# A change to a kernel

A Trainium2 kernel in Tile for eight cores. Each change is traced through the code before it is run; then its result is given, and at the end why.

## The inputs

From the reference program:

~~~python
kernel_name = 'mk_audio_tower_d1_tok_audfeat1024_r4_9bf7d6'
~~~

The reference program's inputs, by name, type and shape, before any split over the cores:

~~~text
x: bfloat16 [16, 256, 256]
L0_tok_W: bfloat16 [512, 256]
L0_tok_b: bfloat16 [256]
L0_attn_Wq: bfloat16 [1024, 256]
L0_attn_Wk: bfloat16 [1024, 256]
L0_attn_Wv: bfloat16 [1024, 256]
L0_attn_Wo: bfloat16 [256, 1024]
L0_attn_bo: bfloat16 [256]
L0_ffn_router_w: bfloat16 [256, 8]
L0_ffn_w1: bfloat16 [8, 256, 256]
L0_ffn_w2: bfloat16 [8, 256, 256]
L0_ffn_shared_gate_up: bfloat16 [256, 512]
L0_ffn_shared_down: bfloat16 [256, 256]
L0_ffn_shared_gate_w: bfloat16 [256, 1]
~~~

## The kernel

This version passes the check below.

~~~python
import concourse.bass as bass
from concourse import mybir
from concourse.masks import make_identity
F32 = mybir.dt.float32
BF16 = mybir.dt.bfloat16
ACT = mybir.ActivationFunctionType
ALU = mybir.AluOpType
AX = mybir.AxisListType
def input_shard_spec():
    return {"x": (("core_a", "core_b", "hbm"), None, None)}
def kernel(tc, ins, outs):
    nc = tc.nc
    out = outs[0]
    x = ins["x"]
    P = 128
    import contextlib
    st = contextlib.ExitStack()
    with st:
        cp = st.enter_context(tc.sbuf_pool(name="const", bufs=1))
        wk = st.enter_context(tc.sbuf_pool(name="work", bufs=3))
        pS = st.enter_context(tc.psum_pool(name="psS", bufs=2))
        pM = st.enter_context(tc.psum_pool(name="psM", bufs=4))
        x_sb = cp.tile([P, 4, 256], BF16, name="x_sb")
        nc.sync.dma_start(out=x_sb[:], in_=x.rearrange("b (t p) d -> p (b t) d", p=P))
        tw = cp.tile([P, 4, 256], BF16, name="tw")
        nc.scalar.dma_start(out=tw[:], in_=ins["L0_tok_W"].rearrange("(k p) e -> p k e", p=P))
        tb = cp.tile([1, 256], BF16, name="tb")
        nc.scalar.dma_start(out=tb[:], in_=ins["L0_tok_b"][None, :])
        wn = {}
        for w in ("Wq", "Wk", "Wv"):
            wn[w] = cp.tile([P, 8, 256], BF16, name=w + "n")
            nc.sync.dma_start(out=wn[w][:], in_=ins["L0_attn_" + w].rearrange("(m p) d -> p m d", p=P))
        won = cp.tile([P, 2, 1024], BF16, name="won")
        nc.sync.dma_start(out=won[:], in_=ins["L0_attn_Wo"].rearrange("(m p) d -> p m d", p=P))
        bo = cp.tile([1, 256], BF16, name="bo")
        nc.sync.dma_start(out=bo[:], in_=ins["L0_attn_bo"][None, :])
        rw = cp.tile([P, 2, 9], BF16, name="rw")
        nc.sync.dma_start(out=rw[:, :, 0:8], in_=ins["L0_ffn_router_w"].rearrange("(k p) e -> p k e", p=P))
        nc.sync.dma_start(out=rw[:, :, 8:9], in_=ins["L0_ffn_shared_gate_w"].rearrange("(k p) e -> p k e", p=P))
        w1 = cp.tile([P, 8, 2, 256], BF16, name="w1")
        w2 = cp.tile([P, 8, 2, 256], BF16, name="w2")
        for h in range(2):
            nc.sync.dma_start(out=w1[:, 4 * h:4 * h + 4], in_=ins["L0_ffn_w1"][4 * h:4 * h + 4].rearrange("e (k p) f -> p e k f", p=P))
            nc.sync.dma_start(out=w2[:, 4 * h:4 * h + 4], in_=ins["L0_ffn_w2"][4 * h:4 * h + 4].rearrange("e (k p) f -> p e k f", p=P))
        sgu = cp.tile([P, 2, 512], BF16, name="sgu")
        nc.sync.dma_start(out=sgu[:], in_=ins["L0_ffn_shared_gate_up"].rearrange("(k p) f -> p k f", p=P))
        sd = cp.tile([P, 2, 256], BF16, name="sd")
        nc.sync.dma_start(out=sd[:], in_=ins["L0_ffn_shared_down"].rearrange("(k p) f -> p k f", p=P))
        ident = cp.tile([P, P], BF16, name="ident")
        make_identity(nc, ident[:])
        ones = cp.tile([1, P], BF16, name="ones")
        nc.vector.memset(ones[:], 1.0)
        nhalf = cp.tile([P, 1], F32, name="nhalf")
        nc.vector.memset(nhalf[:], -0.5)
        def mm(o, l, r, s, e, **kw):
            nc.tensor.matmul(o, l, r, start=s, stop=e, **kw)
        xT = cp.tile([P, 2, 512], BF16, name="xT")
        pt = pM.tile([P, 2, 512], BF16, name="pt", tag="mm")
        for t in range(4):
            for k in range(2):
                nc.tensor.transpose(pt[:, k, t * P:(t + 1) * P], x_sb[:, t, k * P:(k + 1) * P], ident[:])
        nc.vector.tensor_copy(xT[:], pt[:])
        pr = pM.tile([2, 256], F32, name="pr", tag="mm")
        for k in range(2):
            mm(pr[:], xT[:, k, 0:512:256], tw[:, 2 + k, :], k == 0, False)
        mm(pr[:], ones[:, 0:2], tb[:], False, True)
        r_sb = cp.tile([2, 256], BF16, name="r_sb")
        nc.vector.tensor_copy(r_sb[:], pr[:])
        h = cp.tile([P, 4, 256], F32, name="h")
        for t2 in range(2):
            pp = pM.tile([P, 2, 256], F32, name="pp", tag="mm")
            for j in range(2):
                t = 2 * t2 + j
                for k in range(2):
                    mm(pp[:, j, :], xT[:, k, t * P:(t + 1) * P], tw[:, k, :], k == 0, False)
                mm(pp[:, j, :], ident[0:2, t2:t2 + 1].to_broadcast([2, P]), r_sb[:], False, True)
            nc.scalar.activation(h[:, 2 * t2:2 * t2 + 2, :], pp[:], ACT.Gelu)
        def layernorm_T(src, name):
            dstT = cp.tile([P, 2, 512], BF16, name=name + "T")
            ptl = pM.tile([P, 2, 512], BF16, name="pt", tag="mm")
            for t in range(4):
                stt = wk.tile([P, 6], F32, name="stt")
                mv = wk.tile([P, 2], F32, name="mv")
                rs = wk.tile([P, 1], F32, name="rs")
                xn = wk.tile([P, 256], BF16, name="xn")
                nc.vector.bn_stats(stt[:], src[:, t, :])
                nc.vector.bn_aggr(mv[:], stt[:])
                nc.gpsimd.tensor_scalar_add(mv[:, 1:2], mv[:, 1:2], 1e-5)
                nc.gpsimd.tensor_tensor(rs[:], mv[:, 1:2], nhalf[:], op=ALU.pow)
                nc.vector.tensor_scalar(xn[:], src[:, t, :], mv[:, 0:1], rs[:], op0=ALU.subtract, op1=ALU.mult)
                for k in range(2):
                    nc.tensor.transpose(ptl[:, k, t * P:(t + 1) * P], xn[:, k * P:(k + 1) * P], ident[:])
            nc.vector.tensor_copy(dstT[:], ptl[:])
            return dstT
        wT = {}
        for w in ("Wq", "Wk", "Wv"):
            wT[w] = cp.tile([P, 2, 1024], BF16, name=w + "T")
            for k in range(2):
                ptw = pM.tile([P, 1024], BF16, name="pt", tag="mm")
                for m in range(8):
                    nc.tensor.transpose(ptw[:, m * P:(m + 1) * P], wn[w][:, m, k * P:(k + 1) * P], ident[:])
                if k == 0:
                    nc.vector.tensor_copy(wT[w][:, k, :], ptw[:])
                else:
                    nc.scalar.copy(wT[w][:, k, :], ptw[:])
        woT = cp.tile([P, 8, 256], BF16, name="woT")
        for g in range(2):
            ptw = pM.tile([P, 4, 256], BF16, name="pt", tag="mm")
            for kk in range(4):
                for m in range(2):
                    nc.tensor.transpose(ptw[:, kk, m * P:(m + 1) * P], won[:, m, (4 * g + kk) * P:(4 * g + kk + 1) * P], ident[:])
            if g == 0:
                nc.vector.tensor_copy(woT[:, 0:4, :], ptw[:])
            else:
                nc.scalar.copy(woT[:, 4:8, :], ptw[:])
        xnT = layernorm_T(h, "xn")
        V = cp.tile([P, 4, 16, 65], BF16, name="V")
        nc.gpsimd.memset(V[:, :, :, 64:65], 1.0)
        for n in range(2):
            for t in range(4):
                pv = pM.tile([P, 8, 64], F32, name="pv", tag="mm")
                for k in range(2):
                    mm(pv[:], xnT[:, k, t * P:(t + 1) * P], wT["Wv"][:, k, n * 512:(n + 1) * 512], k == 0, k == 1)
                nc.vector.tensor_copy(V[:, t, 8 * n:8 * n + 8, 0:64], pv[:])
                if t % 2 == 0:
                    nc.gpsimd.memset(V[0:1, t, 8 * n:8 * n + 8, :], 0.0)
        QT = cp.tile([P, 8, 512], BF16, name="QT")
        KT = cp.tile([P, 8, 512], BF16, name="KT")
        oS = cp.tile([P, 4, 1024], BF16, name="oS")
        oT = cp.tile([P, 8, 512], BF16, name="oT")
        for p in range(8):
            for w, dst in (("Wq", QT), ("Wk", KT)):
                pq = pM.tile([P, 512], F32, name="pq", tag="mm")
                for k in range(2):
                    mm(pq[:], wT[w][:, k, p * P:(p + 1) * P], xnT[:, k, :], k == 0, k == 1)
                nc.vector.tensor_copy(dst[:, p, :], pq[:])
            for b in range(2):
                ps = pS.tile([P, 2, 2, 256], F32, name="ps", tag="s")
                for kt in range(2):
                    for hh in range(2):
                        c0 = b * 256 + kt * P
                        mm(ps[:, hh, kt, :], KT[64 * hh:64 * hh + 64, p, c0:c0 + P], QT[64 * hh:64 * hh + 64, p, b * 256:(b + 1) * 256], True, True)
                pe = wk.tile([P, 2, 2, 256], BF16, name="pe")
                nc.scalar.activation(pe[:], ps[:], ACT.Exp, scale=0.125)
                po = pM.tile([P, 2, 2, 65], F32, name="po", tag="mm")
                for qt in range(2):
                    for hh in range(2):
                        for kt in range(2):
                            mm(po[:, qt, hh, :], pe[:, hh, kt, qt * P:(qt + 1) * P], V[:, 2 * b + kt, 2 * p + hh, :], kt == 0, kt == 1)
                rc = wk.tile([P, 2, 2, 1], F32, name="rc")
                nc.vector.reciprocal(rc[:], po[:, :, :, 64:65])
                ov = oS[:, 2 * b:2 * b + 2, p * P:(p + 1) * P].rearrange("p t (h d) -> p t h d", h=2)
                nc.vector.tensor_tensor(ov, po[:, :, :, 0:64], rc[:].to_broadcast([P, 2, 2, 64]), op=ALU.mult)
            pto = pM.tile([P, 512], BF16, name="pto", tag="mm")
            for t in range(4):
                nc.tensor.transpose(pto[:, t * P:(t + 1) * P], oS[:, t, p * P:(p + 1) * P], ident[:])
            nc.vector.tensor_copy(oT[:, p, :], pto[:])
        h2 = cp.tile([P, 4, 256], F32, name="h2")
        for t in range(4):
            py = pM.tile([P, 256], F32, name="py", tag="mm")
            mm(py[:], ones[:], bo[:], True, False)
            for p in range(8):
                mm(py[:], oT[:, p, t * P:(t + 1) * P], woT[:, p, :], False, p == 7)
            nc.vector.tensor_tensor(h2[:, t, :], py[:], h[:, t, :], op=ALU.add)
        xn2T = layernorm_T(h2, "xn2")
        pl = pM.tile([P, 4, 9], F32, name="pl", tag="mm")
        for t in range(4):
            for k in range(2):
                mm(pl[:, t, :], xn2T[:, k, t * P:(t + 1) * P], rw[:, k, :], k == 0, k == 1)
        lg = cp.tile([P, 4, 9], F32, name="lg")
        nc.vector.tensor_copy(lg[:], pl[:])
        top = cp.tile([P, 4, 8], F32, name="top")
        ex = cp.tile([P, 4, 8], F32, name="ex")
        comb = cp.tile([P, 4, 9], F32, name="comb")
        combb = cp.tile([P, 4, 9], BF16, name="combb")
        sm = cp.tile([P, 4], F32, name="sm")
        rsm = cp.tile([P, 4], F32, name="rsm")
        for t in range(4):
            nc.vector.max(out=top[:, t, :], in_=lg[:, t, 0:8])
        nc.vector.tensor_tensor(ex[:], lg[:, :, 0:8], top[:, :, 0:1].to_broadcast([P, 4, 8]), op=ALU.subtract)
        nc.scalar.activation(ex[:], ex[:], ACT.Exp)
        nc.scalar.activation(comb[:, :, 8:9], lg[:, :, 8:9], ACT.Tanh, scale=0.5)
        nc.vector.reduce_sum(sm[:], ex[:], axis=AX.X)
        nc.vector.reciprocal(rsm[:], sm[:])
        nc.vector.tensor_tensor(comb[:, :, 0:8], lg[:, :, 0:8], top[:, :, 1:2].to_broadcast([P, 4, 8]), op=ALU.is_ge)
        nc.vector.tensor_tensor(ex[:], ex[:], rsm[:].unsqueeze(2).to_broadcast([P, 4, 8]), op=ALU.mult)
        nc.vector.tensor_tensor(combb[:, :, 0:8], comb[:, :, 0:8], ex[:], op=ALU.mult)
        nc.vector.tensor_scalar(combb[:, :, 8:9], comb[:, :, 8:9], 0.5, 0.5, op0=ALU.mult, op1=ALU.add)
        cb = cp.tile([P, 9, 512], BF16, name="cb")
        for e in range(9):
            pc = pM.tile([P, 512], BF16, name="pc", tag="mm")
            for t in range(4):
                nc.tensor.transpose(pc[:, t * P:(t + 1) * P], combb[:, t, e:e + 1].to_broadcast([P, P]), ident[:])
            nc.vector.tensor_copy(cb[:, e, :], pc[:])
        py2 = pS.tile([P, 4, 256], F32, name="py2", tag="s")
        first = [True, True]
        for e in range(9):
            for f in range(2):
                ph = pM.tile([P, 512], F32, name="ph", tag="mm")
                for k in range(2):
                    lw = w1[:, e, k, f * P:(f + 1) * P] if e < 8 else sgu[:, k, f * P:(f + 1) * P]
                    mm(ph[:], lw, xn2T[:, k, :], k == 0, k == 1)
                hs = wk.tile([P, 512], BF16, name="hs")
                nc.scalar.activation(hs[:], ph[:], ACT.Silu)
                if e == 8:
                    pu = pM.tile([P, 512], F32, name="pu", tag="mm")
                    for k in range(2):
                        mm(pu[:], sgu[:, k, 256 + f * P:256 + (f + 1) * P], xn2T[:, k, :], k == 0, k == 1)
                    hu = wk.tile([P, 512], BF16, name="hu")
                    nc.vector.tensor_tensor(hu[:], pu[:], hs[:], op=ALU.mult)
                    hs = hu
                hc = wk.tile([P, 512], BF16, name="hc")
                nc.vector.tensor_tensor(hc[:], hs[:], cb[:, e, :], op=ALU.mult)
                for t in range(4):
                    r2 = w2[:, e, f, :] if e < 8 else sd[:, f, :]
                    mm(py2[:, t, :], hc[:, t * P:(t + 1) * P], r2, first[t // 2] and t % 2 == 0, e == 8 and f == 1, skip_group_check=True)
                first = [False, False]
        mine = cp.tile([P, 4, 256], BF16, name="mine")
        nc.vector.tensor_tensor(mine[:], py2[:], h2[:], op=ALU.add)
        every = cp.tile([P, 8, 4, 256], BF16, name="every")
        with tc.collective(replica_groups=[list(range(8))], shared_outs=[every[:]], sems=1) as cc:
            (recv,) = cc.sems
            inc = cc.remote_dma_broadcast_einops(every[:].rearrange("p r t d -> p r (t d)"), mine[:].rearrange("p t d -> p (t d)"), remote_sem=recv, repeat="R p f -> S p R f")
            cc.wait_inc(recv, inc, acquire=[every[:]])
        ev = every[:].rearrange("p r (b t) d -> p (r b) t d", t=2)
        ot = out.rearrange("b n d -> n b d")
        nc.sync.dma_start(out=ot[127:255], in_=ev[:, :, 1, :])
        nc.sync.dma_start(out=ot[15:127], in_=ev[16:128, :, 0, :])
        nc.scalar.dma_start(out=ot[0:15], in_=ev[1:16, :, 0, :])
~~~

## The check

Each version is built for the chip and then run in the instruction-level simulator with its race detector on. The run must end, and the outputs must be finite and agree with the reference within bounds. A version can fail by a data race, a semaphore race, a deadlock, NaN or inf, wrong values, a read of memory that it has not written, or a refusal by the build. The simulator fills memory that was never written with NaN and refuses most reads of bytes that still belong to an earlier tile. Tile gives a tile its slot at its first write; tiles of one tag take their slots in the order in which the code first writes them, while other ready work may be reordered; a deadlock over slots is found when the kernel is built. The race detector takes semaphore waits and drains, with what follows from them, as order. Queue order serves between TensorE's matmuls and transposes, except in the row-tile case below; on another engine it does not order a compute instruction's write after an earlier compute instruction's read, whatever the distance. It also counts as data races, when nothing orders them, two engines on one PSUM bank and 32-partition quadrant, reads included; two matmuls from different row tiles of one tiling mode into one bank and quadrant; and two Pool instructions in which different Q7 cores both read or both write the same 16 partitions, the cores being counted from each operand's start partition. A wait on an engine's compute instruction covers its earlier compute instructions. Most reads of SBUF or PSUM bytes last written under another tensor's name are refused, padding included.

## Change 1, to the kernel above

~~~diff
--- before.py
+++ after.py
@@ -1,229 +1,340 @@
+import contextlib
 import concourse.bass as bass
 from concourse import mybir
+from concourse.libnrt import PhysicalAddress, get_dma_mask_from_physical, logical_to_physical_core_id
 from concourse.masks import make_identity
 F32 = mybir.dt.float32
 BF16 = mybir.dt.bfloat16
+U32 = mybir.dt.uint32
 ACT = mybir.ActivationFunctionType
 ALU = mybir.AluOpType
 AX = mybir.AxisListType
+P = 128
 def input_shard_spec():
     return {"x": (("core_a", "core_b", "hbm"), None, None)}
 def kernel(tc, ins, outs):
     nc = tc.nc
     out = outs[0]
     x = ins["x"]
-    P = 128
-    import contextlib
-    st = contextlib.ExitStack()
-    with st:
+    with contextlib.ExitStack() as st:
         cp = st.enter_context(tc.sbuf_pool(name="const", bufs=1))
         wk = st.enter_context(tc.sbuf_pool(name="work", bufs=3))
+        dr = st.enter_context(tc.tile_pool(name="dr", bufs=1, space=bass.MemoryType.DRAM))
         pS = st.enter_context(tc.psum_pool(name="psS", bufs=2))
         pM = st.enter_context(tc.psum_pool(name="psM", bufs=4))
         x_sb = cp.tile([P, 4, 256], BF16, name="x_sb")
-        nc.sync.dma_start(out=x_sb[:], in_=x.rearrange("b (t p) d -> p (b t) d", p=P))
         tw = cp.tile([P, 4, 256], BF16, name="tw")
+        xr = x.rearrange("b (t p) d -> p (b t) d", p=P)
+        nc.sync.dma_start(out=x_sb[:, 0:2, :], in_=xr[:, 0:2, :])
         nc.scalar.dma_start(out=tw[:], in_=ins["L0_tok_W"].rearrange("(k p) e -> p k e", p=P))
-        tb = cp.tile([1, 256], BF16, name="tb")
-        nc.scalar.dma_start(out=tb[:], in_=ins["L0_tok_b"][None, :])
+        nc.sync.dma_start(out=x_sb[:, 2:4, :], in_=xr[:, 2:4, :])
+        tb = cp.tile([P, 256], BF16, name="tb")
+        nc.scalar.dma_start(out=tb[:], in_=ins["L0_tok_b"][None, :].to_broadcast([P, 256]))
         wn = {}
         for w in ("Wq", "Wk", "Wv"):
             wn[w] = cp.tile([P, 8, 256], BF16, name=w + "n")
             nc.sync.dma_start(out=wn[w][:], in_=ins["L0_attn_" + w].rearrange("(m p) d -> p m d", p=P))
         won = cp.tile([P, 2, 1024], BF16, name="won")
         nc.sync.dma_start(out=won[:], in_=ins["L0_attn_Wo"].rearrange("(m p) d -> p m d", p=P))
-        bo = cp.tile([1, 256], BF16, name="bo")
-        nc.sync.dma_start(out=bo[:], in_=ins["L0_attn_bo"][None, :])
+        bo = cp.tile([P, 256], BF16, name="bo")
+        nc.sync.dma_start(out=bo[:], in_=ins["L0_attn_bo"][None, :].to_broadcast([P, 256]))
         rw = cp.tile([P, 2, 9], BF16, name="rw")
         nc.sync.dma_start(out=rw[:, :, 0:8], in_=ins["L0_ffn_router_w"].rearrange("(k p) e -> p k e", p=P))
         nc.sync.dma_start(out=rw[:, :, 8:9], in_=ins["L0_ffn_shared_gate_w"].rearrange("(k p) e -> p k e", p=P))
         w1 = cp.tile([P, 8, 2, 256], BF16, name="w1")
         w2 = cp.tile([P, 8, 2, 256], BF16, name="w2")
-        for h in range(2):
-            nc.sync.dma_start(out=w1[:, 4 * h:4 * h + 4], in_=ins["L0_ffn_w1"][4 * h:4 * h + 4].rearrange("e (k p) f -> p e k f", p=P))
-            nc.sync.dma_start(out=w2[:, 4 * h:4 * h + 4], in_=ins["L0_ffn_w2"][4 * h:4 * h + 4].rearrange("e (k p) f -> p e k f", p=P))
+        for hf in range(2):
+            sl = slice(4 * hf, 4 * hf + 4)
+            nc.sync.dma_start(out=w1[:, sl], in_=ins["L0_ffn_w1"][sl].rearrange("e (k p) f -> p e k f", p=P))
+            nc.sync.dma_start(out=w2[:, sl], in_=ins["L0_ffn_w2"][sl].rearrange("e (k p) f -> p e k f", p=P))
         sgu = cp.tile([P, 2, 512], BF16, name="sgu")
         nc.sync.dma_start(out=sgu[:], in_=ins["L0_ffn_shared_gate_up"].rearrange("(k p) f -> p k f", p=P))
         sd = cp.tile([P, 2, 256], BF16, name="sd")
         nc.sync.dma_start(out=sd[:], in_=ins["L0_ffn_shared_down"].rearrange("(k p) f -> p k f", p=P))
         ident = cp.tile([P, P], BF16, name="ident")
         make_identity(nc, ident[:])
-        ones = cp.tile([1, P], BF16, name="ones")
-        nc.vector.memset(ones[:], 1.0)
-        nhalf = cp.tile([P, 1], F32, name="nhalf")
+        nhalf = cp.tile([P, 2], F32, name="nhalf")
         nc.vector.memset(nhalf[:], -0.5)
+        iota = cp.tile([P, 8], F32, name="iota")
+        for e in range(8):
+            nc.gpsimd.memset(iota[:, e:e + 1], float(e))
+        V = cp.tile([P, 4, 16, 65], BF16, name="V")
+        nc.gpsimd.memset(V[:, :, :, 64:65], 1.0)
+        combb = cp.tile([P, 4, P], BF16, name="combb")
+        nc.gpsimd.memset(combb[:], 0.0)
+        recv = cp.tile([P, 7, 4, 256], BF16, name="recv")
         def mm(o, l, r, s, e, **kw):
-            nc.tensor.matmul(o, l, r, start=s, stop=e, **kw)
+            return nc.tensor.matmul(o, l, r, start=s, stop=e, **kw)
         xT = cp.tile([P, 2, 512], BF16, name="xT")
-        pt = pM.tile([P, 2, 512], BF16, name="pt", tag="mm")
-        for t in range(4):
+        h = cp.tile([P, 4, 256], F32, name="h")
+        hb = cp.tile([P, 4, 256], F32, name="hb")
+        h2 = cp.tile([P, 4, 256], F32, name="h2")
+        xnT = cp.tile([P, 2, 512], BF16, name="xnT")
+        xn2T = cp.tile([P, 2, 512], BF16, name="xn2T")
+        wT = {w: cp.tile([P, 2, 1024], BF16, name=w + "T") for w in ("Wq", "Wk", "Wv")}
+        woT = cp.tile([P, 8, 256], BF16, name="woT")
+        oS = cp.tile([P, 4, 1024], BF16, name="oS")
+        oT = cp.tile([P, 8, 512], BF16, name="oT")
+        den = cp.tile([P, 2, 8, 2, 2], F32, name="den")
+        cb = cp.tile([P, 2, 9, 256], BF16, name="cb")
+        mine = cp.tile([P, 4, 256], BF16, name="mine")
+        r_sb = cp.tile([P, 256], BF16, name="r_sb")
+        def x_transpose(b):
+            pt = pM.tile([P, 2, 256], BF16, name="pt", tag="m")
+            for j in range(2):
+                for k in range(2):
+                    nc.tensor.transpose(pt[:, k, j * P:(j + 1) * P], x_sb[:, 2 * b + j, k * P:(k + 1) * P], ident[:])
+            nc.vector.tensor_copy(xT[:, :, b * 256:(b + 1) * 256], pt[:])
+        def token_proj(b):
+            pr = pM.tile([P, 256], F32, name="pr", tag="m")
             for k in range(2):
-                nc.tensor.transpose(pt[:, k, t * P:(t + 1) * P], x_sb[:, t, k * P:(k + 1) * P], ident[:])
-        nc.vector.tensor_copy(xT[:], pt[:])
-        pr = pM.tile([2, 256], F32, name="pr", tag="mm")
-        for k in range(2):
-            mm(pr[:], xT[:, k, 0:512:256], tw[:, 2 + k, :], k == 0, False)
-        mm(pr[:], ones[:, 0:2], tb[:], False, True)
-        r_sb = cp.tile([2, 256], BF16, name="r_sb")
-        nc.vector.tensor_copy(r_sb[:], pr[:])
-        h = cp.tile([P, 4, 256], F32, name="h")
-        for t2 in range(2):
-            pp = pM.tile([P, 2, 256], F32, name="pp", tag="mm")
-            for j in range(2):
-                t = 2 * t2 + j
+                mm(pr[:], xT[:, k, b * 256:b * 256 + 128], tw[:, 2 + k, :], k == 0, k == 1)
+            rb = wk.tile([P, 256], BF16, name="rb", bufs=2)
+            nc.vector.tensor_tensor(rb[:], pr[:], tb[:], op=ALU.add)
+            pp = pM.tile([P, 2, 256], F32, name="pp", tag="m")
+            for j in range(2):
+                t = 2 * b + j
                 for k in range(2):
                     mm(pp[:, j, :], xT[:, k, t * P:(t + 1) * P], tw[:, k, :], k == 0, False)
-                mm(pp[:, j, :], ident[0:2, t2:t2 + 1].to_broadcast([2, P]), r_sb[:], False, True)
-            nc.scalar.activation(h[:, 2 * t2:2 * t2 + 2, :], pp[:], ACT.Gelu)
-        def layernorm_T(src, name):
-            dstT = cp.tile([P, 2, 512], BF16, name=name + "T")
-            ptl = pM.tile([P, 2, 512], BF16, name="pt", tag="mm")
-            for t in range(4):
-                stt = wk.tile([P, 6], F32, name="stt")
-                mv = wk.tile([P, 2], F32, name="mv")
-                rs = wk.tile([P, 1], F32, name="rs")
-                xn = wk.tile([P, 256], BF16, name="xn")
-                nc.vector.bn_stats(stt[:], src[:, t, :])
-                nc.vector.bn_aggr(mv[:], stt[:])
-                nc.gpsimd.tensor_scalar_add(mv[:, 1:2], mv[:, 1:2], 1e-5)
-                nc.gpsimd.tensor_tensor(rs[:], mv[:, 1:2], nhalf[:], op=ALU.pow)
-                nc.vector.tensor_scalar(xn[:], src[:, t, :], mv[:, 0:1], rs[:], op0=ALU.subtract, op1=ALU.mult)
-                for k in range(2):
-                    nc.tensor.transpose(ptl[:, k, t * P:(t + 1) * P], xn[:, k * P:(k + 1) * P], ident[:])
-            nc.vector.tensor_copy(dstT[:], ptl[:])
-            return dstT
-        wT = {}
-        for w in ("Wq", "Wk", "Wv"):
-            wT[w] = cp.tile([P, 2, 1024], BF16, name=w + "T")
-            for k in range(2):
-                ptw = pM.tile([P, 1024], BF16, name="pt", tag="mm")
-                for m in range(8):
-                    nc.tensor.transpose(ptw[:, m * P:(m + 1) * P], wn[w][:, m, k * P:(k + 1) * P], ident[:])
-                if k == 0:
-                    nc.vector.tensor_copy(wT[w][:, k, :], ptw[:])
-                else:
-                    nc.scalar.copy(wT[w][:, k, :], ptw[:])
-        woT = cp.tile([P, 8, 256], BF16, name="woT")
-        for g in range(2):
-            ptw = pM.tile([P, 4, 256], BF16, name="pt", tag="mm")
+                mm(pp[:, j, :], ident[:, 0:1].to_broadcast([P, P]), rb[:], False, True)
+            nc.scalar.activation(h[:, 2 * b:2 * b + 2, :], pp[:], ACT.Gelu)
+        def layernorm_T(src, dstT, b, ceng):
+            stt = wk.tile([P, 2, 6], F32, name="stt")
+            mv = wk.tile([P, 2, 2], F32, name="mv")
+            ve = wk.tile([P, 2], F32, name="ve")
+            rs = wk.tile([P, 2], F32, name="rs")
+            xn = wk.tile([P, 2, 256], BF16, name="xn")
+            pt = pM.tile([P, 2, 256], BF16, name="pt", tag="m")
+            for j in range(2):
+                nc.vector.bn_stats(stt[:, j, :], src[:, 2 * b + j, :])
+            for j in range(2):
+                nc.vector.bn_aggr(mv[:, j, :], stt[:, j, :])
+            nc.vector.tensor_scalar_add(ve[:], mv[:, :, 1], 1e-5)
+            nc.gpsimd.tensor_tensor(rs[:], ve[:], nhalf[:], op=ALU.pow)
+            for j in range(2):
+                nc.vector.tensor_scalar(xn[:, j, :], src[:, 2 * b + j, :], mv[:, j, 0:1], rs[:, j:j + 1], op0=ALU.subtract, op1=ALU.mult)
+                for k in range(2):
+                    nc.tensor.transpose(pt[:, k, j * P:(j + 1) * P], xn[:, j, k * P:(k + 1) * P], ident[:])
+            nc.vector.tensor_copy(dstT[:, :, b * 256:(b + 1) * 256], pt[:])
+        def copy(eng, o, i):
+            if eng == "v":
+                nc.vector.tensor_copy(o, i)
+            else:
+                nc.scalar.copy(o, i)
+        def w_transpose(w, k, eng):
+            ptw = pM.tile([P, 1024], BF16, name="ptw", tag="m")
+            for m in range(8):
+                nc.tensor.transpose(ptw[:, m * P:(m + 1) * P], wn[w][:, m, k * P:(k + 1) * P], ident[:])
+            copy(eng, wT[w][:, k, :], ptw[:])
+        def wo_transpose(g, eng):
+            ptw = pM.tile([P, 4, 256], BF16, name="ptw", tag="m")
             for kk in range(4):
                 for m in range(2):
                     nc.tensor.transpose(ptw[:, kk, m * P:(m + 1) * P], won[:, m, (4 * g + kk) * P:(4 * g + kk + 1) * P], ident[:])
-            if g == 0:
-                nc.vector.tensor_copy(woT[:, 0:4, :], ptw[:])
+            copy(eng, woT[:, 4 * g:4 * g + 4, :], ptw[:])
+        def v_proj(t, n, eng):
+            pv = pM.tile([P, 8, 64], F32, name="pv", tag="m")
+            for k in range(2):
+                mm(pv[:], xnT[:, k, t * P:(t + 1) * P], wT["Wv"][:, k, n * 512:(n + 1) * 512], k == 0, k == 1)
+            copy(eng, V[:, t, 8 * n:8 * n + 8, 0:64], pv[:])
+            if t % 2 == 0:
+                nc.gpsimd.memset(V[0:1, t, 8 * n:8 * n + 8, :], 0.0)
+        qk = {}
+        def qk_proj(u):
+            b, p = divmod(u, 8)
+            pq = pM.tile([P, 2, 256], F32, name="pq", tag="m")
+            for i, w in enumerate(("Wq", "Wk")):
+                for k in range(2):
+                    mm(pq[:, i, :], wT[w][:, k, p * P:(p + 1) * P], xnT[:, k, b * 256:(b + 1) * 256], k == 0, k == 1)
+            qk[u] = wk.tile([P, 2, 256], BF16, name="qk", bufs=4)
+            nc.vector.tensor_copy(qk[u][:], pq[:])
+        pe = {}
+        def scores(u):
+            ps = pS.tile([P, 2, 2, 256], F32, name="ps", tag="s")
+            t = qk.pop(u)
+            for kt in range(2):
+                for hh in range(2):
+                    r = slice(64 * hh, 64 * hh + 64)
+                    mm(ps[:, hh, kt, :], t[r, 1, kt * P:(kt + 1) * P], t[r, 0, :], True, True)
+            pe[u] = wk.tile([P, 2, 2, 256], BF16, name="pe", bufs=3)
+            nc.scalar.activation(pe[u][:], ps[:], ACT.Exp, scale=0.125)
+        def attend(u):
+            b, p = divmod(u, 8)
+            pp = pe.pop(u)
+            po = pM.tile([P, 2, 2, 65], F32, name="po", tag="m")
+            for qt in range(2):
+                for hh in range(2):
+                    for kt in range(2):
+                        mm(po[:, qt, hh, :], pp[:, hh, kt, qt * P:(qt + 1) * P], V[:, 2 * b + kt, 2 * p + hh, :], kt == 0, kt == 1)
+            dn = den[:, b, p]
+            nc.vector.tensor_scalar_add(dn, po[:, :, :, 64], 1e-10)
+            rc = wk.tile([P, 2, 2], F32, name="rc")
+            nc.vector.reciprocal(rc[:], dn)
+            ov = oS[:, 2 * b:2 * b + 2, p * P:(p + 1) * P].rearrange("p t (h d) -> p t h d", h=2)
+            nc.vector.tensor_tensor(ov, po[:, :, :, 0:64], rc[:].unsqueeze(3).to_broadcast([P, 2, 2, 64]), op=ALU.mult)
+        def o_transpose(u, eng):
+            b, p = divmod(u, 8)
+            pto = pM.tile([P, 256], BF16, name="pto", tag="m")
+            for j in range(2):
+                nc.tensor.transpose(pto[:, j * P:(j + 1) * P], oS[:, 2 * b + j, p * P:(p + 1) * P], ident[:])
+            copy(eng, oT[:, p, b * 256:(b + 1) * 256], pto[:])
+        def wo_proj(b):
+            py = pM.tile([P, 2, 256], F32, name="py", tag="m")
+            for j in range(2):
+                t = 2 * b + j
+                for p in range(8):
+                    mm(py[:, j, :], oT[:, p, t * P:(t + 1) * P], woT[:, p, :], p == 0, p == 7)
+                nc.vector.tensor_tensor(h2[:, t, :], py[:, j, :], hb[:, t, :], op=ALU.add)
+        def router(b):
+            tt = slice(2 * b, 2 * b + 2)
+            pl = pM.tile([P, 2, 9], F32, name="pl", tag="m")
+            for j in range(2):
+                t = 2 * b + j
+                for k in range(2):
+                    mm(pl[:, j, :], xn2T[:, k, t * P:(t + 1) * P], rw[:, k, :], k == 0, k == 1)
+            lg = wk.tile([P, 2, 9], F32, name="lg")
+            nc.vector.tensor_copy(lg[:], pl[:])
+            top = wk.tile([P, 2, 8], F32, name="top")
+            idx = wk.tile([P, 2, 8], U32, name="idx")
+            idf = wk.tile([P, 2, 2], F32, name="idf")
+            ex = wk.tile([P, 2, 8], F32, name="ex")
+            m1 = wk.tile([P, 2, 8], F32, name="m1")
+            m2 = wk.tile([P, 2, 8], F32, name="m2")
+            sg = wk.tile([P, 2, 1], F32, name="sg")
+            sm = wk.tile([P, 2], F32, name="sm")
+            rsm = wk.tile([P, 2], F32, name="rsm")
+            for j in range(2):
+                nc.vector.max(out=top[:, j, :], in_=lg[:, j, 0:8])
+            nc.vector.tensor_tensor(ex[:], lg[:, :, 0:8], top[:, :, 0:1].to_broadcast([P, 2, 8]), op=ALU.subtract)
+            nc.scalar.activation(ex[:], ex[:], ACT.Exp)
+            nc.scalar.activation(sg[:], lg[:, :, 8:9], ACT.Tanh, scale=0.5)
+            for j in range(2):
+                nc.vector.max_index(idx[:, j, :], top[:, j, :], lg[:, j, 0:8])
+            nc.vector.tensor_copy(idf[:], idx[:, :, 0:2])
+            ib = iota[:].unsqueeze(1).to_broadcast([P, 2, 8])
+            nc.vector.tensor_tensor(m1[:], ib, idf[:, :, 0:1].to_broadcast([P, 2, 8]), op=ALU.is_equal)
+            nc.vector.tensor_tensor(m2[:], ib, idf[:, :, 1:2].to_broadcast([P, 2, 8]), op=ALU.is_equal)
+            nc.vector.tensor_tensor(m1[:], m1[:], m2[:], op=ALU.add)
+            nc.vector.reduce_sum(sm[:], ex[:], axis=AX.X)
+            nc.vector.tensor_scalar_mul(sm[:], sm[:], 2.0)
+            nc.vector.reciprocal(rsm[:], sm[:])
+            nc.vector.tensor_tensor(ex[:], ex[:], rsm[:].unsqueeze(2).to_broadcast([P, 2, 8]), op=ALU.mult)
+            nc.vector.tensor_tensor(combb[:, tt, 0:8], m1[:], ex[:], op=ALU.mult)
+            nc.vector.tensor_scalar(combb[:, tt, 8:9], sg[:], 0.25, 0.25, op0=ALU.mult, op1=ALU.add)
+            pc = pM.tile([P, 256], BF16, name="pc", tag="m")
+            for j in range(2):
+                nc.tensor.transpose(pc[:, j * P:(j + 1) * P], combb[:, 2 * b + j, :], ident[:])
+            ct = wk.tile([9, 256], BF16, name="ct")
+            nc.vector.tensor_copy(ct[:], pc[0:9, :])
+            cd = dr.tile([9, 256], BF16, name="cd%d" % b)
+            nc.sync.dma_start(out=cd[:], in_=ct[:])
+            nc.sync.dma_start(out=cb[:, b], in_=cd[:].unsqueeze(0).to_broadcast([P, 9, 256]))
+        acc = {}
+        def moe_hidden(b, j):
+            toks = slice(b * 256, b * 256 + 256)
+            ps = pS.tile([P, 2, 2, 256], F32, name="ps", tag="s")
+            for i in range(2):
+                for f in range(2):
+                    for k in range(2):
+                        lw = w1[:, 2 * j + i, k, f * P:(f + 1) * P] if j < 4 else sgu[:, k, i * 256 + f * P:i * 256 + (f + 1) * P]
+                        mm(ps[:, i, f, :], lw, xn2T[:, k, toks], k == 0, k == 1)
+            n = 2 if j < 4 else 1
+            th = wk.tile([P, 2, 2, 256], F32, name="th", bufs=2)
+            hs = wk.tile([P, 2, 2, 256], BF16, name="hs", bufs=2)
+            hc = wk.tile([P, 2, 2, 256], BF16, name="hc", bufs=2)
+            nc.scalar.activation(th[:, 0:n], ps[:, 0:n], ACT.Tanh, scale=0.5)
+            nc.vector.scalar_tensor_tensor(hs[:, 0:n], th[:, 0:n], 1.0, ps[:, 0:n], op0=ALU.add, op1=ALU.mult)
+            if j == 4:
+                nc.vector.tensor_tensor(hs[:, 1], hs[:, 0], ps[:, 1], op=ALU.mult)
+                nc.vector.tensor_tensor(hc[:, 0], hs[:, 1], cb[:, b, 8:9, :].to_broadcast([P, 2, 256]), op=ALU.mult)
             else:
-                nc.scalar.copy(woT[:, 4:8, :], ptw[:])
-        xnT = layernorm_T(h, "xn")
-        V = cp.tile([P, 4, 16, 65], BF16, name="V")
-        nc.gpsimd.memset(V[:, :, :, 64:65], 1.0)
-        for n in range(2):
-            for t in range(4):
-                pv = pM.tile([P, 8, 64], F32, name="pv", tag="mm")
-                for k in range(2):
-                    mm(pv[:], xnT[:, k, t * P:(t + 1) * P], wT["Wv"][:, k, n * 512:(n + 1) * 512], k == 0, k == 1)
-                nc.vector.tensor_copy(V[:, t, 8 * n:8 * n + 8, 0:64], pv[:])
-                if t % 2 == 0:
-                    nc.gpsimd.memset(V[0:1, t, 8 * n:8 * n + 8, :], 0.0)
-        QT = cp.tile([P, 8, 512], BF16, name="QT")
-        KT = cp.tile([P, 8, 512], BF16, name="KT")
-        oS = cp.tile([P, 4, 1024], BF16, name="oS")
-        oT = cp.tile([P, 8, 512], BF16, name="oT")
-        for p in range(8):
-            for w, dst in (("Wq", QT), ("Wk", KT)):
-                pq = pM.tile([P, 512], F32, name="pq", tag="mm")
-                for k in range(2):
-                    mm(pq[:], wT[w][:, k, p * P:(p + 1) * P], xnT[:, k, :], k == 0, k == 1)
-                nc.vector.tensor_copy(dst[:, p, :], pq[:])
+                for i in range(2):
+                    nc.vector.tensor_tensor(hc[:, i], hs[:, i], cb[:, b, 2 * j + i:2 * j + i + 1, :].to_broadcast([P, 2, 256]), op=ALU.mult)
+            return hc
+        def moe_out(b, j, hc):
+            if j == 0:
+                acc[b] = pM.tile([P, 2, 256], F32, name="acc", tag="m")
+            for i in range(2 if j < 4 else 1):
+                for f in range(2):
+                    r2 = w2[:, 2 * j + i, f, :] if j < 4 else sd[:, f, :]
+                    for t in range(2):
+                        mm(acc[b][:, t, :], hc[:, i, f, t * P:(t + 1) * P], r2, j == 0 and i == 0 and f == 0 and t == 0, j == 4 and f == 1, skip_group_check=True)
+        def finish(b):
+            for j in range(2):
+                nc.vector.tensor_tensor(mine[:, 2 * b + j, :], acc[b][:, j, :], h2[:, 2 * b + j, :], op=ALU.add)
+        x_transpose(0)
+        token_proj(0)
+        layernorm_T(h, xnT, 0, "v")
+        x_transpose(1)
+        token_proj(1)
+        w_transpose("Wq", 0, "a")
+        w_transpose("Wq", 1, "v")
+        w_transpose("Wk", 0, "a")
+        w_transpose("Wk", 1, "v")
+        w_transpose("Wv", 0, "a")
+        w_transpose("Wv", 1, "v")
+        layernorm_T(h, xnT, 1, "v")
+        for t in range(4):
+            nc.gpsimd.tensor_tensor(hb[:, t, :], h[:, t, :], bo[:], op=ALU.add)
+        qk_proj(0)
+        qk_proj(1)
+        scores(0)
+        v_proj(0, 0, "v")
+        v_proj(1, 0, "a")
+        late = {0: [lambda: v_proj(0, 1, "v"), lambda: v_proj(1, 1, "v")], 1: [lambda: wo_transpose(0, "v")], 2: [lambda: wo_transpose(1, "v")],
+                4: [lambda: v_proj(2, 0, "v"), lambda: v_proj(3, 0, "v")], 5: [lambda: v_proj(2, 1, "v"), lambda: v_proj(3, 1, "v")],
+                10: [lambda: wo_proj(0)], 11: [lambda: layernorm_T(h2, xn2T, 0, "v")], 13: [lambda: router(0)]}
+        for u in range(16):
+            if u + 2 < 16:
+                qk_proj(u + 2)
+            if u + 1 < 16:
+                scores(u + 1)
+            for f in late.get(u, ()):
+                f()
+            attend(u)
+            if u:
+                o_transpose(u - 1, "a")
+        hcs = {}
+        hcs[0] = moe_hidden(0, 0)
+        o_transpose(15, "a")
+        hcs[1] = moe_hidden(0, 1)
+        moe_out(0, 0, hcs[0])
+        wo_proj(1)
+        hcs[2] = moe_hidden(0, 2)
+        moe_out(0, 1, hcs[1])
+        layernorm_T(h2, xn2T, 1, "v")
+        hcs[3] = moe_hidden(0, 3)
+        moe_out(0, 2, hcs[2])
+        router(1)
+        hcs[4] = moe_hidden(0, 4)
+        moe_out(0, 3, hcs[3])
+        hcs[5] = moe_hidden(1, 0)
+        moe_out(0, 4, hcs[4])
+        finish(0)
+        for j in range(1, 5):
+            hcs[5 + j] = moe_hidden(1, j)
+            moe_out(1, j - 1, hcs[4 + j])
+        moe_out(1, 4, hcs[9])
+        finish(1)
+        with tc.collective(replica_groups=[list(range(8))], shared_outs=[recv[:]], sems=2) as cc:
             for b in range(2):
-                ps = pS.tile([P, 2, 2, 256], F32, name="ps", tag="s")
-                for kt in range(2):
-                    for hh in range(2):
-                        c0 = b * 256 + kt * P
-                        mm(ps[:, hh, kt, :], KT[64 * hh:64 * hh + 64, p, c0:c0 + P], QT[64 * hh:64 * hh + 64, p, b * 256:(b + 1) * 256], True, True)
-                pe = wk.tile([P, 2, 2, 256], BF16, name="pe")
-                nc.scalar.activation(pe[:], ps[:], ACT.Exp, scale=0.125)
-                po = pM.tile([P, 2, 2, 65], F32, name="po", tag="mm")
-                for qt in range(2):
-                    for hh in range(2):
-                        for kt in range(2):
-                            mm(po[:, qt, hh, :], pe[:, hh, kt, qt * P:(qt + 1) * P], V[:, 2 * b + kt, 2 * p + hh, :], kt == 0, kt == 1)
-                rc = wk.tile([P, 2, 2, 1], F32, name="rc")
-                nc.vector.reciprocal(rc[:], po[:, :, :, 64:65])
-                ov = oS[:, 2 * b:2 * b + 2, p * P:(p + 1) * P].rearrange("p t (h d) -> p t h d", h=2)
-                nc.vector.tensor_tensor(ov, po[:, :, :, 0:64], rc[:].to_broadcast([P, 2, 2, 64]), op=ALU.mult)
-            pto = pM.tile([P, 512], BF16, name="pto", tag="mm")
-            for t in range(4):
-                nc.tensor.transpose(pto[:, t * P:(t + 1) * P], oS[:, t, p * P:(p + 1) * P], ident[:])
-            nc.vector.tensor_copy(oT[:, p, :], pto[:])
-        h2 = cp.tile([P, 4, 256], F32, name="h2")
-        for t in range(4):
-            py = pM.tile([P, 256], F32, name="py", tag="mm")
-            mm(py[:], ones[:], bo[:], True, False)
-            for p in range(8):
-                mm(py[:], oT[:, p, t * P:(t + 1) * P], woT[:, p, :], False, p == 7)
-            nc.vector.tensor_tensor(h2[:, t, :], py[:], h[:, t, :], op=ALU.add)
-        xn2T = layernorm_T(h2, "xn2")
-        pl = pM.tile([P, 4, 9], F32, name="pl", tag="mm")
-        for t in range(4):
-            for k in range(2):
-                mm(pl[:, t, :], xn2T[:, k, t * P:(t + 1) * P], rw[:, k, :], k == 0, k == 1)
-        lg = cp.tile([P, 4, 9], F32, name="lg")
-        nc.vector.tensor_copy(lg[:], pl[:])
-        top = cp.tile([P, 4, 8], F32, name="top")
-        ex = cp.tile([P, 4, 8], F32, name="ex")
-        comb = cp.tile([P, 4, 9], F32, name="comb")
-        combb = cp.tile([P, 4, 9], BF16, name="combb")
-        sm = cp.tile([P, 4], F32, name="sm")
-        rsm = cp.tile([P, 4], F32, name="rsm")
-        for t in range(4):
-            nc.vector.max(out=top[:, t, :], in_=lg[:, t, 0:8])
-        nc.vector.tensor_tensor(ex[:], lg[:, :, 0:8], top[:, :, 0:1].to_broadcast([P, 4, 8]), op=ALU.subtract)
-        nc.scalar.activation(ex[:], ex[:], ACT.Exp)
-        nc.scalar.activation(comb[:, :, 8:9], lg[:, :, 8:9], ACT.Tanh, scale=0.5)
-        nc.vector.reduce_sum(sm[:], ex[:], axis=AX.X)
-        nc.vector.reciprocal(rsm[:], sm[:])
-        nc.vector.tensor_tensor(comb[:, :, 0:8], lg[:, :, 0:8], top[:, :, 1:2].to_broadcast([P, 4, 8]), op=ALU.is_ge)
-        nc.vector.tensor_tensor(ex[:], ex[:], rsm[:].unsqueeze(2).to_broadcast([P, 4, 8]), op=ALU.mult)
-        nc.vector.tensor_tensor(combb[:, :, 0:8], comb[:, :, 0:8], ex[:], op=ALU.mult)
-        nc.vector.tensor_scalar(combb[:, :, 8:9], comb[:, :, 8:9], 0.5, 0.5, op0=ALU.mult, op1=ALU.add)
-        cb = cp.tile([P, 9, 512], BF16, name="cb")
-        for e in range(9):
-            pc = pM.tile([P, 512], BF16, name="pc", tag="mm")
-            for t in range(4):
-                nc.tensor.transpose(pc[:, t * P:(t + 1) * P], combb[:, t, e:e + 1].to_broadcast([P, P]), ident[:])
-            nc.vector.tensor_copy(cb[:, e, :], pc[:])
-        py2 = pS.tile([P, 4, 256], F32, name="py2", tag="s")
-        first = [True, True]
-        for e in range(9):
-            for f in range(2):
-                ph = pM.tile([P, 512], F32, name="ph", tag="mm")
-                for k in range(2):
-                    lw = w1[:, e, k, f * P:(f + 1) * P] if e < 8 else sgu[:, k, f * P:(f + 1) * P]
-                    mm(ph[:], lw, xn2T[:, k, :], k == 0, k == 1)
-                hs = wk.tile([P, 512], BF16, name="hs")
-                nc.scalar.activation(hs[:], ph[:], ACT.Silu)
-                if e == 8:
-                    pu = pM.tile([P, 512], F32, name="pu", tag="mm")
-                    for k in range(2):
-                        mm(pu[:], sgu[:, k, 256 + f * P:256 + (f + 1) * P], xn2T[:, k, :], k == 0, k == 1)
-                    hu = wk.tile([P, 512], BF16, name="hu")
-                    nc.vector.tensor_tensor(hu[:], pu[:], hs[:], op=ALU.mult)
-                    hs = hu
-                hc = wk.tile([P, 512], BF16, name="hc")
-                nc.vector.tensor_tensor(hc[:], hs[:], cb[:, e, :], op=ALU.mult)
-                for t in range(4):
-                    r2 = w2[:, e, f, :] if e < 8 else sd[:, f, :]
-                    mm(py2[:, t, :], hc[:, t * P:(t + 1) * P], r2, first[t // 2] and t % 2 == 0, e == 8 and f == 1, skip_group_check=True)
-                first = [False, False]
-        mine = cp.tile([P, 4, 256], BF16, name="mine")
-        nc.vector.tensor_tensor(mine[:], py2[:], h2[:], op=ALU.add)
-        every = cp.tile([P, 8, 4, 256], BF16, name="every")
-        with tc.collective(replica_groups=[list(range(8))], shared_outs=[every[:]], sems=1) as cc:
-            (recv,) = cc.sems
-            inc = cc.remote_dma_broadcast_einops(every[:].rearrange("p r t d -> p r (t d)"), mine[:].rearrange("p t d -> p (t d)"), remote_sem=recv, repeat="R p f -> S p R f")
-            cc.wait_inc(recv, inc, acquire=[every[:]])
-        ev = every[:].rearrange("p r (b t) d -> p (r b) t d", t=2)
-        ot = out.rearrange("b n d -> n b d")
-        nc.sync.dma_start(out=ot[127:255], in_=ev[:, :, 1, :])
-        nc.sync.dma_start(out=ot[15:127], in_=ev[16:128, :, 0, :])
-        nc.scalar.dma_start(out=ot[0:15], in_=ev[1:16, :, 0, :])
+                for arm in tc.SwitchCoreId([mybir.EngineType.Pool], n=512):
+                    r = arm.logical % 8
+                    if r == 0:
+                        if b == 0:
+                            cc.wait_entry_barrier(synchronizes=[recv[:]])
+                        total = 0
+                        for s in range(1, 8):
+                            sp = logical_to_physical_core_id(arm.logical + s, arm.node_id_4)
+                            total += bin(get_dma_mask_from_physical(sp, arm.pa.phys)).count("1")
+                        cc.wait_inc(cc.sems[b], total, acquire=[recv[:, :, 2 * b:2 * b + 2, :]])
+                    else:
+                        dp = logical_to_physical_core_id(arm.logical - r, arm.node_id_4)
+                        pa = PhysicalAddress.from_phys(dp, node_id=arm.node_id_4)
+                        cc.remote_dma(recv[:, r - 1, 2 * b:2 * b + 2, :], mine[:, 2 * b:2 * b + 2, :], remote_sem=cc.sems[b], pid=pa.pnc, routing_id=pa.rid, dma_engine_mask=get_dma_mask_from_physical(arm.pa.phys, dp))
+        ot = out.rearrange("(r b) n d -> n r b d", b=2)
+        for b in range(2):
+            for lo, hi, j in ((127, 255, 1), (15, 127, 0), (0, 15, 0)):
+                s = slice(0, 128) if j else slice(lo + 1, hi + 1)
+                nc.sync.dma_start(out=ot[lo:hi, 1:8, b, :], in_=recv[s, :, 2 * b + j, :])
+                nc.scalar.dma_start(out=ot[lo:hi, 0, b, :], in_=mine[s, 2 * b + j, :])
~~~

### Trace

1. Hunks in order.
- Header: imports, `U32`, `P` at module level, DRAM pool `dr`.
- Loads: x in two halves; `tb`, `bo` broadcast to 128 rows.
- Constants: `nhalf` [P,2], `iota`, early `V` memset, `combb` padded to 128 columns and zeroed, `recv` [P,7,4,256], `r_sb`.
- Helpers: token, norm, weight and QKV steps per batch; PSUM tag "m" (4 slots) and "s" (2 slots).
- Attention: unit u = 8b+p; `qk` 4 slots, `pe` 3, `den` with 1e-10.
- Router: `max_index`, `iota` compare, halved weights, transpose to `ct`, DRAM `cd`, broadcast to `cb`.
- MoE: tanh form of SiLU, expert pairs, one `acc` bank per batch.
- Tail: gather to rank 0 with two semaphores; output from `recv` and `mine`.

2. Space. "s" is 2·2·256·4 = 4096 B, two banks, twice: 4 banks. Every "m" tile is at most 2048 B, four slots: 4 banks. The total is the 8 banks that exist. SBUF constants come to roughly 125 KiB and work tiles roughly 34 KiB, far under about 208 KiB. `r_sb` is never written or read, so it supplies no bad bytes.

3. Token projection. Is row 0 of each batch still the added row? For b=1 the stationary slice is `xT[:, k, 256:384]`, so `pr` row 0 is token 0 of batch 1. `rb` adds `tb` on all rows. `ident[:, 0:1].to_broadcast([P, P])` has a one only on contraction row 0, so each output row receives `rb[0]`. The other `rb` rows are finite, so zero times them is zero. `pp` opens j=1 after j=0 has ended; clearing bits then harms nothing.

4. LayerNorm. `ve` is [P,2] from `mv[:, :, 1]`; `rs` is [P,2] by Pool pow, all operands in SBUF. The two Pool inputs share partitions 0–127, each core its own. `xn[:, j]` uses scalar `rs[:, j:j + 1]`, one per token. Values match the old form. `hb` = h + bo on Pool reads SBUF only, and `bo` now holds all rows.

5. V and the mask. Attend for u=0 reads heads 0,1 of t=0,1, written by `v_proj(0, 0)` and `v_proj(1, 0)`. u=4 reads heads 8,9, written under `late[0]`. u=8 reads t=2,3, written at u=4 and u=5. For even t the Pool memset of row 0 follows the copy, clearing the ones column too. Column 64 and row 0 both belong to core 0 where they overlap. Every byte is written before its read.

6. Attention rotation. `qk(0)`, `qk(1)`, `scores(0)`; at u=0 come `qk(2)`, `scores(1)`, attend 0. At u=13 come `qk(15)` and `scores(14)`. In the written order two `qk` tiles at most are live against four slots, and two `pe` against three. `scores` puts hh=0 in bank 0 and hh=1 in bank 1, so the row tiles 0 and 64 never share a bank. `po` groups close one by one.

7. `wo_proj`: can PE write `py[:, 1]` while VectorE reads `py[:, 0]`, one bank? The Trainium skill's PSUM page counts this as a collision regardless of columns. Both accesses name one tile, and Tile serializes two engines on one bank within a tensor. The j=1 start waits for the j=0 read. For timing, `wo_proj(0)` at u=10 follows `o_transpose(7)` at u=8, and `wo_proj(1)` follows `o_transpose(15)`.

8. Router. `lg` row j gives sorted `top`; `max_index` gives U32 positions, the first two are copied to F32 and compared with 0…7. The softmax denominator still sums all eight, now doubled. Shared weight is 0.25·tanh(x/2)+0.25, half the sigmoid. `combb` columns 9–127 are zero from the Pool memset, so the transpose meets no NaN. `pc[0:9]` goes to `ct`, `cd`, then `cb[:, b]`; the DRAM tile is a tracked tile, so the second DMA waits for the first. Repeating a DMA source is legal.

9. MoE values. `hs` = (tanh(x/2)+1)·x = 2·SiLU(x), cancelled by the halved weights. For j=4, `ps[:, 0]` is gate and `ps[:, 1]` up; n=1 means only written parts of `th` and `hs` are read, and `hs[:, 1]` is written before use. `scalar_tensor_tensor` has one PSUM input. ScalarE reads `ps` first and VectorE needs `th`, so the two do not overlap there.

10. `acc` flags. Only j=0, i=0, f=0, t=0 starts: it clears the whole 2 KiB bank's bits. t=1 then overwrites where bits are clear, and the rest accumulate. `acc` is one whole bank, so no other group clears it. The last writes are j=4, f=1. The loop calls `moe_out(1, 0, hcs[5])` through `hcs[8]`, then `hcs[9]`: indices agree.

11. Slot deadlock. `acc[0]` holds one "m" slot from `moe_out(0, 0)` to `finish(0)`; `py`, `pt`, `pl`, `pc` pass through the other three, each consumed before it is needed again. `hc` has two slots: `hcs[2]` is written after `moe_out(0, 0)` has read `hcs[0]`. No cycle appears.

12. Gather on rank 0. Rank r sends `mine[:, 2b:2b+2]` to `recv[:, r - 1, 2b:2b+2]` of rank 0. Seven senders fill seven disjoint slots. Each half has its own semaphore, and the wait adds the set bits of mask(source, destination) for s=1..7, the same mask arguments as the sender uses. No partial count can come from the other half. `recv` has its own bufs=1 slot, with no earlier user for an early write to disturb. How senders meet the entry barrier lies inside `remote_dma`, which is not printed.

13. Output on rank 0. lo=127: s=0:128, tile 1. lo=15: s=16:128, tile 0. lo=0: s=1:16. The slots 1:8 match `recv`'s seven and slot 0 is `mine`. Tokens and batches match the old layout.

14. Output on ranks 1–7. The output DMAs are unguarded, and no line writes `recv` there. Those ranks copy NaN to their own `out`, and put their own `mine` in slot 0. Does this count? If every rank's copy is judged, or if a DMA from unwritten SBUF is refused, the version fails as E or G. If the result is taken from rank 0, those copies are never looked at. The printed lines do not say which copy is compared. The seven-slot layout is consistent only with rank 0 being the one judged. This stays open.

15. Weighing. Compute, banks, slots and counts close. The riskiest access is the read of `recv`: on rank 0 `cc.wait_inc(cc.sems[b], total, acquire=...)` closes it, while on the other ranks nothing does. The forecast is a narrow pass, on the reading that only rank 0's result matters; otherwise the unwritten `recv` would be the first failure.

Verdict before the run: it passes the check (chance of passing: 56 in 100).

### Result

The version read memory that it had not written, or went out of bounds.

~~~text
concourse.bass_interp.WorkerFailure: Worker process crashed during simulation: 7 (exit code 1)
Worker 7 raised RuntimeError: Attempt to read data for sbuf tensor recv_158 (id: 24) accessed memory that's uninitialized
~~~

## Trying a fix

Step 14 found it: worker 7 never fills `recv`, so its output DMAs read the uninitialized `recv_158`. Since every core writes `out`, a repair must give all ranks all eight slots. Guarding the stores would leave seven outputs unwritten; zeros would leave them wrong.

~~~diff
--- before.py
+++ after.py
@@ -63,5 +63,5 @@
         combb = cp.tile([P, 4, P], BF16, name="combb")
         nc.gpsimd.memset(combb[:], 0.0)
-        recv = cp.tile([P, 7, 4, 256], BF16, name="recv")
+        recv = cp.tile([P, 2, 8, 2, 256], BF16, name="recv")
         def mm(o, l, r, s, e, **kw):
             return nc.tensor.matmul(o, l, r, start=s, stop=e, **kw)
@@ -319,22 +319,10 @@
         with tc.collective(replica_groups=[list(range(8))], shared_outs=[recv[:]], sems=2) as cc:
             for b in range(2):
-                for arm in tc.SwitchCoreId([mybir.EngineType.Pool], n=512):
-                    r = arm.logical % 8
-                    if r == 0:
-                        if b == 0:
-                            cc.wait_entry_barrier(synchronizes=[recv[:]])
-                        total = 0
-                        for s in range(1, 8):
-                            sp = logical_to_physical_core_id(arm.logical + s, arm.node_id_4)
-                            total += bin(get_dma_mask_from_physical(sp, arm.pa.phys)).count("1")
-                        cc.wait_inc(cc.sems[b], total, acquire=[recv[:, :, 2 * b:2 * b + 2, :]])
-                    else:
-                        dp = logical_to_physical_core_id(arm.logical - r, arm.node_id_4)
-                        pa = PhysicalAddress.from_phys(dp, node_id=arm.node_id_4)
-                        cc.remote_dma(recv[:, r - 1, 2 * b:2 * b + 2, :], mine[:, 2 * b:2 * b + 2, :], remote_sem=cc.sems[b], pid=pa.pnc, routing_id=pa.rid, dma_engine_mask=get_dma_mask_from_physical(arm.pa.phys, dp))
+                inc = cc.remote_dma_broadcast_einops(recv[:, b].rearrange("p r t d -> p r (t d)"), mine[:, 2 * b:2 * b + 2, :].rearrange("p t d -> p (t d)"), remote_sem=cc.sems[b], repeat="R p f -> S p R f")
+                cc.wait_inc(cc.sems[b], inc, acquire=[recv[:, b]])
         ot = out.rearrange("(r b) n d -> n r b d", b=2)
         for b in range(2):
             for lo, hi, j in ((127, 255, 1), (15, 127, 0), (0, 15, 0)):
                 s = slice(0, 128) if j else slice(lo + 1, hi + 1)
-                nc.sync.dma_start(out=ot[lo:hi, 1:8, b, :], in_=recv[s, :, 2 * b + j, :])
-                nc.scalar.dma_start(out=ot[lo:hi, 0, b, :], in_=mine[s, 2 * b + j, :])
+                nc.sync.dma_start(out=ot[lo:hi, 0:4, b, :], in_=recv[s, b, 0:4, j, :])
+                nc.scalar.dma_start(out=ot[lo:hi, 4:8, b, :], in_=recv[s, b, 4:8, j, :])
~~~

Both halves now reach every core, each on its own semaphore, and the output DMAs wait for the returned count before reading eight written slots. Rank and batch order match the passing kernel. `recv` grows by 2 KiB per partition, which fits. The new risk is two broadcasts inside one collective; a race or wrong value in the rewritten compute may also have been hidden by the early crash. A pass is likelier than not. Chance of passing: 80 in 100.

The patched version passed the check.

The run confirms that giving every core all eight slots closes the fault; the patched version was not run on a chip. It does not show that a repair "must give all ranks all eight slots": the message asks only that the bytes read were written, and no printed line says which core's `out` is compared. The patch cures the fault, giving up the gather to rank 0 with its switch; two helper imports and `PhysicalAddress` stay unused.

## Why change 1 failed

The deciding rule is the check's own: a DMA's read of SBUF that the version has not written is a failure on any core, whichever core's output is compared. Before the change these lines were protected because the broadcast wrote all eight slots of `every` on each core, and the output DMAs, as later reads of the `acquire=` buffer, waited for its count.

On a chip, rank 0's data would not be affected by this; the other ranks would copy stale bytes into their own `out` (not run).

The trace in hindsight. Step 14 found the fault: "no line writes `recv` there". It named a refused DMA from unwritten SBUF as one way to fail, but then left the outcome open with the question which rank's output is judged, and step 15 forecast a pass "on the reading that only rank 0's result matters". The refusal of an unwritten read does not depend on that. The check lists it as a failure in itself, separate from wrong values, and the ranks other than 0 are simulated too. The unguarded `in_=recv[...]` DMA settled it before the run. Step 14's wording that ranks "copy NaN" should have given way to a refused read.

Step 12 closed `recv` on the ground that it has no earlier user. That covers overwriting on rank 0, not initialization elsewhere. Step 15 is right that `cc.wait_inc(...)` closes the read on rank 0 and that nothing closes it elsewhere: the call executes nothing by itself, but rank 0's later reads of the `acquire=` slices wait for the count.

The patched version keeps the unused `r_sb` and passes, which bears out step 2's remark that it does no harm.

To carry over. When an all-to-all exchange becomes a gather to one core, list for every other core who writes the receive buffer before each read outside the rank switch. A DMA's read of unwritten SBUF fails this check even where that core's result is not needed.
